# A change to a kernel

A Trainium2 kernel in raw Bass. Each change is traced through the code before it is run; then its result is given, and at the end why.

## The inputs

From the reference program:

~~~python
kernel_name = 'mk_macaron_d1_jaxref_r4_9f0356'
~~~

The reference program's inputs, by name, type and shape:

~~~text
L0_attn_x: float32 [4, 512, 512]
L0_attn_W_qkvz: float32 [512, 12288]
L0_attn_W_ba: float32 [512, 64]
L0_attn_conv_w: float32 [8192, 4]
L0_attn_dt_bias: float32 [32]
L0_attn_A_log: float32 [32]
L0_attn_norm_w: float32 [128]
L0_attn_W_out: float32 [4096, 512]
L0_ffn_gate_cp: float32 [8134]
L0_ffn_up_cp: float32 [8134]
L0_ffn_down_cp: float32 [8134]
~~~

## The kernel

This version passes the check below. Parts that the changes do not touch are left out, as marked.

~~~python
from contextlib import ExitStack
import numpy as np
import concourse.bass as bass
from concourse import mybir
F32 = mybir.dt.float32
F16 = mybir.dt.float16
F32R = mybir.dt.float32r
BF16 = mybir.dt.bfloat16
U8 = mybir.dt.uint8
I32 = mybir.dt.int32
ALU = mybir.AluOpType
ACT = mybir.ActivationFunctionType
P = 128
B, S, H = 4, 512, 512
TOK = B * S
HB = H // P
NK, NV, R = 16, 32, 2
D = 128
CH = S // P
NCH = TOK // P
# ... lines 21 to 23 left out
HEADCOL = 2 * D + 2 * R * D
EPS_LN, EPS_RMS = 1e-5, 1e-6
# ... lines 26 to 38 left out
        self.sem, self.n = sem, 0
    def up(self, ins):
        ins.then_inc(self.sem, 1)
        self.n += 1
        return ins
# ... lines 44 to 47 left out
        came, queue = {}, []
# ... lines 49 to 106 left out
    own = low != high
# ... lines 108 to 111 left out
        at = np.nonzero(own[r])[0]
# ... lines 113 to 120 left out
        at = np.nonzero(own[:, i])[0]
# ... lines 122 to 135 left out
    rows = np.zeros((IB, P), int)
# ... lines 137 to 139 left out
        rows[b] = got
# ... lines 141 to 160 left out
    part = [(20, 20, 20), (20, 20, 20), (20, 20, 20), (16, 24, 24)]
# ... lines 162 to 191 left out
    X = 3 * WINS + WINS + 1 + L
# ... lines 193 to 234 left out
    row, col = i[:, None], i[None, :]
# ... lines 236 to 256 left out
def spline_phase(nc, geo, wts, sums_in, taps_in, phase_in, gpow_in, dpow_in, gmask_in, dmask_in, gsum_in, dsum_in, cst_in):
    X, L, step, part = geo["X"], len(geo["extra"]), geo["step"], geo["part"]
    NG, ND = 2 * IB * SEGS, 4 * X
    UNITS = 8
    with ExitStack() as ctx:
        sems = []
        def sb(name, shape, dt=F32):
            return ctx.enter_context(nc.sbuf_tensor("sp_" + name, shape, dt))
        def sem(name):
            sems.append(ctx.enter_context(nc.semaphore("sp_" + name)))
            return sems[-1]
# ... lines 268 to 275 left out
        own = sb("own", [P, 4 * P])
# ... lines 277 to 296 left out
        with nc.Block() as block:
# ... lines 298 to 316 left out
            def _(dve):
                V = nc.vector
                count = [0]
                def chain(ins):
                    count[0] += 1
                    ins.then_inc(link, 1)
                    dve.wait_ge(link, count[0])
# ... lines 324 to 500 left out
def ffn_phase(nc, tag, geo, x_dram, res_dram, y_dram, cst_in, turn_in, wts, w_dram, w_known, w_in, extra_in, rows=(), rows_in=(), stored=None):
# ... lines 502 to 504 left out
    L = len(extra)
    LOADED, STORED = (16, 16 * len(runs)) if w_known else (16 * len(runs), 64)
    with ExitStack() as ctx:
        sems = []
        def sb(name, shape, dt=F32):
            return ctx.enter_context(nc.sbuf_tensor(tag + name, shape, dt))
        def sem(name):
            sems.append(ctx.enter_context(nc.semaphore(tag + name)))
            return sems[-1]
        ident = sb("ident", [P, P])
        keep = sb("keep", [P, 3])
        half = sb("half", [P, 4])
        xnext = sb("xnext", [P, 4, H])
        stats = sb("stats", [P, 4, 6])
        mv = sb("mv", [P, 4, 2])
        rstd = sb("rstd", [P, 4])
        x_hi = sb("x_hi", [P, 2, HB, 512], F32R)
        x_lo = sb("x_lo", [P, 2, HB, 512], F32R)
# ... lines 523 to 535 left out
        consts_in, half_set, iextra_set = sem("consts_in"), sem("half_set"), sem("iextra_set")
# ... lines 537 to 559 left out
        with nc.Block() as block:
# ... lines 561 to 692 left out
            def _(dve):
                V = nc.vector
                links = Counted(link)
                def chain(ins):
                    links.up(ins)
                    dve.wait_ge(links.sem, links.n)
# ... lines 699 to 747 left out
                        V.tensor_tensor(sg[:, k, :], sg[:, k, :], bank("up", at)[:], ALU.mult).then_inc(prod_done, 1)
# ... lines 749 to 913 left out
PART = HEADCOL // 3
STEPS = 2 * LEVELS
PSTEPS = STEPS - R
# ... lines 917 to 927 stand in the diff
        def sb(name, shape, dt=F32):
            return ctx.enter_context(nc.sbuf_tensor("nm_" + name, shape, dt))
# ... lines 930 to 936 stand in the diff
        resid = sb("resid", [P, NCH - 2 * CH, H])
# ... lines 938 to 945 stand in the diff
        stats = sb("stats", [P, NCH, 6])
        mv = sb("mv", [P, NCH, 2])
        rstd = sb("rstd", [P, NCH])
        shift = sb("shift", [P, NCH])
        normed = sb("normed", [P, 3, H])
        ba = sb("ba", [P, NCH, NK, 2 * R])
# ... lines 952 to 958 stand in the diff
        tail = ctx.enter_context(nc.psum_tensor("nm_tail", [P, 512], F32))
        ident_in, consts_in, x_in = sem("ident_in"), sem("consts_in"), rows_in + [sem(f"x_in{b}") for b in range(2, B)]
        half_set, stats_done, rstd_done, normed_done, turned, xhi_done, xlo_done, split = (
            sem("half_set"), sem("stats_done"), sem("rstd_done"), sem("normed_done"), sem("turned"), sem("xhi_done"), sem("xlo_done"), sem("split"))
        baT_done, baT_copied = sem("baT_done"), sem("baT_copied")
        ba_done, ba_copied, a_done, soft_done, g_done, tail_done, gates_done, link, alink, plink = (
            sem("ba_done"), sem("ba_copied"), sem("a_done"), sem("soft_done"), sem("g_done"), sem("tail_done"),
            sem("gates_done"), sem("link"), sem("alink"), sem("plink"))
# ... lines 967 to 973 stand in the diff
        def chunk(c):
            return rows[c // CH][:, c % CH, :] if c < 2 * CH else resid[:, c - 2 * CH, :]
# ... lines 976 to 979 left out
        with nc.Block() as block:
            @block.sync
            def _(sp):
                xv = x_dram.rearrange("(b c p) h -> b p c h", b=B, p=P)
# ... lines 984 to 1033 stand in the diff
                def chain(ins):
                    count[0] += 1
                    ins.then_inc(link, 1)
                    dve.wait_ge(link, count[0])
# ... lines 1038 to 1042 left out
                for c in range(NCH):
                    dve.wait_ge(x_in[c // CH], 16)
                    chain(nc.vector.bn_stats(stats[:, c, :], chunk(c)))
# ... lines 1046 to 1053 stand in the diff
                    at = slice(i * 8, (i + 1) * 8)
                    dve.wait_ge(ba_copied, i + 1)
                    nc.vector.tensor_tensor(araw[:, :, at], a_raw[:, :, at], per_head(dtb)[:, :, at], ALU.add).then_inc(a_done, 1)
                    dve.wait_ge(exp_b, i + 1)
# ... lines 1058 to 1063 stand in the diff
                dve.wait_ge(mul_done, 1)
                chain(nc.vector.tensor_copy(g_hi[:], expo[:]))
# ... lines 1066 to 1068 left out
            def _(act):
                def copy_ba_T(b):
# ... lines 1071 to 1077 stand in the diff
                        act.wait_ge(turned, c - 2)
                    nc.scalar.activation(normed[:, c % 3, :], chunk(c), ACT.Identity, bias=shift[:, c:c + 1],
                                         scale=rstd[:, c:c + 1]).then_inc(normed_done, 1)
# ... lines 1081 to 1084 left out
                def copy_ba(i):
# ... lines 1086 to 1093 left out
                    nc.scalar.activation(expo[:, :, at], expo[:, :, at], ACT.Exp, scale=-1.0).then_inc(alink, 1)
# ... lines 1095 to 1101 stand in the diff
                    if c >= 9 and c % CH == 1:
# ... lines 1103 to 1119 left out
            def _(pe):
                pe.wait_ge(ident_in, 16)
# ... lines 1122 to 1128 stand in the diff
                    out = ba_T_ps[b % 2][:]
                    for j in range(HB):
# ... lines 1131 to 1144 left out
                for c in range(NCH):
# ... lines 1146 to 1152 left out
                    for j in range(HB):
                        last = nc.tensor.transpose(turn[c % 3][:, j * P:(j + 1) * P], normed[:, c % 3, j * P:(j + 1) * P], ident)
# ... lines 1155 to 1161 stand in the diff
                pe.wait_ge(grown_done, B)
                for q in range(4):
                    last = nc.tensor.transpose(turn[1][:, q * P:(q + 1) * P],
# ... lines 1165 to 1182 stand in the diff
        cv_v = sb("cv_v", [P, 2, R, S])
        cv_z = sb("cv_z", [P, 2, S])
        th = sb("th", [P, 2, S])
# ... lines 1186 to 1188 left out
        scale = sb("scale", [P, 2, CH])
        qe = sb("qe", [P, 2, CH])
        kn = sb("kn", [P, CH, D])
# ... lines 1192 to 1199 stand in the diff
        nllo = sb("nllo", [P, R, S], F16)
        t16 = sb("t16", [P, R, 2, S], F16)
        pm = sb("pm", [P, R, S], F16)
        pml = sb("pml", [P, LEVELS - 1, R, S], F16)
        pm0 = sb("pm0", [P, R, S], F16)
        aqk = sb("aqk", [P, R, S])
        t1, osq = sq, aqk
        kg = sb("kg", [P, R, S - P])
        qg = sb("qg", [P, R, S - P])
        ks = sb("ks", [P, R, CH - 1, D])
# ... lines 1210 to 1217 stand in the diff
        psM = ctx.enter_context(nc.psum_tensor("at_misc", [P, 512], F32))
# ... lines 1219 to 1222 left out
        psU, psY = psT[1][:, 0:R * D], psT[1][:, R * D:2 * R * D]
# ... lines 1224 to 1238 stand in the diff
            return {n: Counted(sems[n]) for n in names if n.startswith(prefix)}
# ... lines 1240 to 1242 left out
        def wait(eng, name, value):
            value += AHEAD.get(name, 0)
            if value > 0:
                eng.wait_ge(sems[name], value)
# ... lines 1247 to 1254 left out
        def grown(t, level):
# ... lines 1256 to 1263 stand in the diff
                    sp.wait_ge(sems["p_kg"], R * unit)
                sp.dma_start(gb[:].rearrange("p r s -> p (r s)"), decay_dram[unit // B:unit // B + 1, unit % B, :].to_broadcast([P, R * S])).then_inc(sems["l_gb"], 16)
            def load_gates(kh):
                if kh > 0:
                    load_taps(sp, conv_w, cw_raw, kh, sems["l_taps"])
                sp.dma_start(gates[kh % 2][:].rearrange("p a c r -> p (a c r)"), gate_dram[kh]).then_inc(sems["l_gates"], 16)
            xv, yv = (t.rearrange("(b c p) h -> b p c h", b=B, p=P) for t in (x_dram, y_dram))
            def load_rows(unit):
                sp.dma_start(rows[unit % 2][:], (xv if unit < B else yv)[unit % B]).then_inc(sems["l_x"], 16)
            def store_rows(unit):
                sp.wait_ge(sems["d_y"], WPROD * (unit + 1))
# ... lines 1275 to 1281 left out
            sp.wait_ge(gates_out, 16)
            load_gates(0)
            sp.wait_ge(decay_out, 16)
# ... lines 1285 to 1293 stand in the diff
                        sp.wait_ge(sems["a_d"], R * CH * first)
# ... lines 1295 to 1311 stand in the diff
            sp.wait_ge(out_done, 16 * UNITS)
# ... lines 1313 to 1598 left out
        def act_pass(act):
            own = counters("a_")
            A = nc.scalar.activation
            for j, has_delta, has_prep, behind, ends in slots():
# ... lines 1603 to 1625 left out
                def tanh_z(u):
                    if has_prep:
                        wait(act, "p_silu", 3 * j + u - 3)
                    elif u == Z0_U:
                        wait(act, "d_silu", j)
# ... lines 1631 to 1637 stand in the diff
                    for c in range(CH):
# ... lines 1639 to 1684 left out
                    own["a_sqo"].up(last)
# ... lines 1686 to 1692 stand in the diff
                if has_delta:
# ... lines 1694 to 1759 left out
        def dve_pass(dve):
            own = counters("d_")
            V = nc.vector
            link = own["d_link"]
            def chain(ins):
                link.up(ins)
                dve.wait_ge(link.sem, link.n)
            for j, has_delta, has_prep, behind, ends in slots():
# ... lines 1768 to 1783 left out
                    own["d_silu"].up(V.scalar_tensor_tensor(conv_out(u), th[:, u % 2, :], 1.0, conv_out(u), ALU.add, ALU.mult))
# ... lines 1785 to 1787 left out
                    own["d_z"].up(V.scalar_tensor_tensor(cv_z[:, u - Z0_U, :], th[:, u % 2, :], 1.0, unit_bank[u][:], ALU.add, ALU.mult))
# ... lines 1789 to 1791 left out
                    own["d_aqk"].up(V.scalar_tensor_tensor(aqk[:, h, :], psM[:], -1.0, e2[:, h, :], ALU.mult, ALU.mult))
                def minus_l(i, h):
# ... lines 1794 to 1801 left out
                                                      ALU.mult, ALU.mult)
# ... lines 1803 to 1815 stand in the diff
                if has_delta:
# ... lines 1817 to 1828 left out
                if behind:
                    for c in range(WPROD):
# ... lines 1831 to 1836 stand in the diff
                        wait(dve, "s_p", PSTEPS * j + s - R + 1)
# ... lines 1838 to 1840 left out
                        mask = cst16[:, C16_LEVEL + (level - 1) * P // 2:C16_LEVEL + level * P // 2].rearrange("p (b m) -> p b m", m=m)
                        own["d_p"].up(V.tensor_tensor(pml[:, level - 1, g].rearrange("p (c b a m) -> p c b a m", c=CH, a=2, m=m)[:, :, :, 0, :],
                                                      psP[:, 0:S // 2].rearrange("p (c b m) -> p c b m", c=CH, m=m),
                                                      mask.unsqueeze(1).to_broadcast([P, CH, P // 2 // m, m]), ALU.mult))
# ... lines 1845 to 1849 left out
                        own["d_e"].up(V.tensor_tensor(pm[:, g].rearrange("p (c t) -> p c t", c=CH), psP[:].rearrange("p (c t) -> p c t", c=CH),
                                                      two16.unsqueeze(1).to_broadcast([P, CH, P]), ALU.add))
# ... lines 1852 to 1881 left out
                        own["d_gate"].up(V.tensor_tensor(gated_of(h), psO[h].rearrange("p (c v) -> p c v", c=CH), gated_of(h), ALU.mult))
# ... lines 1883 to 1890 left out
        def pool_pass(pool):
            own = counters("p_")
            G = nc.gpsimd
            link = own["p_link"]
            def chain(ins):
                link.up(ins)
# ... lines 1897 to 1920 stand in the diff
                def out_scale(of):
                    wait(pool, "a_sqo", R * (of + 1))
                    wait(pool, "a_sq", of)
# ... lines 1924 to 1935 left out
                    own["p_silu"].up(G.tensor_tensor(x, x, th[:, u % 2, :], ALU.add))
# ... lines 1937 to 1964 left out
                if has_prep:
# ... lines 1966 to 1978 left out
                    wait(pool, "a_kn", j)
# ... lines 1980 to 1986 stand in the diff
                    mask_g(1)
# ... lines 1988 to 2032 left out
        with nc.Block() as block:
            @block.sync
            def _(sp):
# ... lines 2036 to 2042 stand in the diff
                for n in names:
                    if n[0] == "p":
                        pool.sem_clear(sems[n])
# ... lines 2046 to 2051 left out
            def _(dve):
# ... lines 2053 to 2055 left out
                for one in spent[0::2]:
                    dve.sem_clear(one)
            @block.tensor
            def _(pe):
# ... lines 2060 to 2072 stand in the diff
        stored, gates_out, decay_out = (outer.enter_context(nc.semaphore(n)) for n in ("stored", "gates_out", "decay_out"))
# ... lines 2074 to 2098 stand in the diff
def kernel(L0_attn_x, L0_attn_W_qkvz, L0_attn_W_ba, L0_attn_conv_w, L0_attn_dt_bias, L0_attn_A_log, L0_attn_norm_w,
# ... lines 2100 to 2104 left out
    def give(name, a):
        arrays[name] = np.ascontiguousarray(a)
        return nc.dram_tensor(name, arrays[name].shape, mybir.dt.from_np(arrays[name].dtype), kind="ExternalInput").ap()
    cst, cst16 = constants()
    geo = ffn_geometry()
    order_in, order_out = geo["order_in"], geo["order_out"]
    x = np.asarray(L0_attn_x).reshape(TOK, H)
    ins = [give("x_in", x[:, order_in]), give("x_res", x[:, order_out]),
           give("w_qkvz", np.asarray(L0_attn_W_qkvz)[order_in]), give("w_ba", np.asarray(L0_attn_W_ba)[order_in])]
# ... lines 2114 to 2116 left out
    X, each = geo["X"], IB * SEGS
# ... lines 2118 to 2129 left out
    spline_in = [give("in_taps", taps), give("in_phase", phase), give("in_gpow", geo["gpow"]), give("in_dpow_in", dpow),
# ... lines 2131 to 2136 stand in the diff
~~~

## The check

Each version is built for the chip and then run in the instruction-level simulator with its race detector on. The run must end, and the outputs must be finite and agree with the reference within bounds. A version can fail by a data race, a semaphore race, a deadlock, NaN or inf, wrong values, a read of memory that it has not written, or a refusal by the build. The simulator fills memory that was never written with NaN and refuses most reads of bytes that still belong to an earlier tile. The race detector takes semaphore waits and drains, with what follows from them, as order. Queue order serves between TensorE's matmuls and transposes, except in the row-tile case below; on another engine it does not order a compute instruction's write after an earlier compute instruction's read, whatever the distance. It also counts as data races, when nothing orders them, two engines on one PSUM bank and 32-partition quadrant, reads included; two matmuls from different row tiles of one tiling mode into one bank and quadrant; and two Pool instructions in which different Q7 cores both read or both write the same 16 partitions, the cores being counted from each operand's start partition. A wait on an engine's compute instruction covers its earlier compute instructions. Most reads of SBUF or PSUM bytes last written under another tensor's name are refused, padding included.

## Change 1, to the kernel above

~~~diff
--- before.py
+++ after.py
@@ -917,11 +917,22 @@
 WPROD = CH
 UNITS = NK * B
 Q_EPS = 64 * D * D * EPS_RMS
+X_EXP, W_EXP, GATED_EXP = 11, 14, -23
+TINY = 2.0 ** -90
+def power_of_two(V, chain, mp, spread, mask, n):
+    chain(V.tensor_reduce(mp[:, 0:n], spread[:, :, 0:n].rearrange("p q n -> p n q"), mybir.AxisListType.X, ALU.max, apply_absolute_value=True))
+    chain(V.tensor_scalar(mp[:, 0:n], mp[:, 0:n], TINY, None, ALU.max))
+    chain(V.tensor_tensor(mp[:, 0:n].bitcast(I32), mp[:, 0:n].bitcast(I32), mask[:, 0:n], ALU.bitwise_and))
+def head_scales(V, chain, tab, mp, rcp, factors):
+    chain(V.reciprocal(rcp[:], mp[:]))
+    V.tensor_tensor(tab[:, 0:4], rcp[:], factors[:, 0:4], ALU.mult)
+    chain(V.tensor_tensor(tab[:, 4:8], mp[:], factors[:, 4:8], ALU.mult))
+    return V.tensor_tensor(tab[:, 7:8], tab[:, 7:8], mp[:, 2:3], ALU.mult)
 def load_taps(sp, conv_w, cw_raw, kh, done):
     sp.dma_start(cw_raw[:, 0, :], conv_w[kh * D + NK * D:(kh + 1) * D + NK * D, :]).then_inc(done, 16)
     sp.dma_start(cw_raw[:, 1, :], conv_w[kh * D:(kh + 1) * D, :]).then_inc(done, 16)
     sp.dma_start(cw_raw[:, 2:4, :], conv_w[kh * (R * D) + 2 * NK * D:(kh + 1) * (R * D) + 2 * NK * D, :].rearrange("(r p) t -> p r t", p=P)).then_inc(done, 16)
-def norm_phase(nc, x_dram, w_ba_in, dt_in, alog_in, cst_in, cst16_in, w_qkvz, conv_w, norm_w, kept, rows, rows_in, stored, all_stored, x_hi, x_lo,
+def norm_phase(nc, x_dram, w_ba_in, dt_in, alog_in, cst_in, cst16_in, w_qkvz, conv_w, norm_w, w_out, mask_in, ba_dram, most_dram, kept, rows, rows_in, stored, all_stored, x_hi, x_lo,
                gate_dram, decay_dram, gates_out, decay_out):
     spent = []
     with ExitStack() as ctx:
@@ -930,7 +941,7 @@
         def sem(name):
             spent.append(ctx.enter_context(nc.semaphore("nm_" + name)))
             return spent[-1]
-        w_hi, w_lo, cw, cw_raw, cst, cst16, nw, sums_r, half = kept
+        w_hi, w_lo, cw, cw_raw, cst, cst16, nw, sums_r, half, raw_w, raw_o, tab, factors, exponent, most, spread, mp, rcp = kept
         ident, incl = (cst[:, a:a + P] for a in (C_ID, C_INCL))
         gates = sb("gates", [P, NK, GATES, NCH, R])
         grown_T = sb("grown_T", [P, 4, P])
@@ -938,8 +949,11 @@
         later = sb("later", [P, P])
         grown = sb("grown", [P, NK, B, R, CH])
         w_ba = sb("w_ba", [P, HB, P])
-        ba_hi = sb("ba_hi", [P, HB, P], F32R)
-        ba_lo = sb("ba_lo", [P, HB, P], F32R)
+        ba_hi = sb("ba_hi", [P, HB, P], F16)
+        ba_lo = sb("ba_lo", [P, HB, P], F16)
+        ba_most = sb("ba_most", [P, 1])
+        ba_spread = sb("ba_spread", [P, P, 1])
+        ba_tab = sb("ba_tab", [P, 2])
         ba_T = sb("ba_T", [2 * NV, 2, S])
         dtb = sb("dtb", [P, NV])
         nega = sb("nega", [P, NV])
@@ -952,7 +966,6 @@
         g_hi = sb("g_hi", [P, NK, NCH, R], F32R)
         araw = sb("araw", [P, NK, NCH, R])
         expo = sb("expo", [P, NK, NCH, R])
-        raws = [sb(f"raw{i}", [P, HB, HEADCOL // 3]) for i in range(3)]
         turn = [ctx.enter_context(nc.psum_tensor(f"nm_turn{i}", [P, 512], F32)) for i in range(3)]
         ba_ps = [ctx.enter_context(nc.psum_tensor(f"nm_ba{i}", [P, 512], F32)) for i in range(2)]
         ba_T_ps = [ctx.enter_context(nc.psum_tensor(f"nm_baT{i}", [P, 512], F32)) for i in range(2)]
@@ -967,7 +980,10 @@
         exp_a, exp_b, mul_done = sem("exp_a"), sem("exp_b"), sem("mul_done")
         head_done, grown_done, grown_turned, grown_copied = (
             sem("head_done"), sem("grown_done"), sem("grown_turned"), sem("grown_copied"))
-        raw_in, taps_in, more_in, w_split = [sem(f"raw_in{i}") for i in range(3)], sem("taps_in"), sem("more_in"), sem("w_split")
+        raw_in, taps_in, more_in, w_split = [sem(f"raw_in{i}") for i in range(4)], sem("taps_in"), sem("more_in"), sem("w_split")
+        ba_in, small_in, factors_set, ba_max, ba_stored, ba_back, ba_scaled, head_max, head_stored, head_back, head_scaled = (
+            sem(n) for n in ("ba_in", "small_in", "factors_set", "ba_max", "ba_stored", "ba_back", "ba_scaled",
+                             "head_max", "head_stored", "head_back", "head_scaled"))
         kind = [gates[:, :, k] for k in range(GATES)]
         b_raw = ba[:, :, :, 0:R].rearrange("p c k r -> p k c r")
         a_raw = ba[:, :, :, R:2 * R].rearrange("p c k r -> p k c r")
@@ -984,50 +1000,73 @@
                 sp.dma_start(cst[:], cst_in[:, 0:C_LATER]).then_inc(ident_in, 16)
                 sp.dma_start(later[:], cst_in[:, C_LATER:C_END]).then_inc(consts_in, 16)
                 sp.wait_ge(half_set, 2)
-                sp.dma_start(w_ba[:, :, 0:2 * NV], w_ba_in.rearrange("(j p) n -> p j n", p=P)).then_inc(consts_in, 16)
+                sp.dma_start(w_ba[:, :, 0:2 * NV], w_ba_in.rearrange("(j p) n -> p j n", p=P)).then_inc(ba_in, 16)
+                sp.dma_start(nw[:], norm_w.rearrange("(p a) -> p a", a=1)).then_inc(small_in, 16)
+                sp.dma_start(exponent[:], mask_in).then_inc(small_in, 16)
                 sp.dma_start(dtb[:], dt_in.partition_broadcast(P)).then_inc(consts_in, 16)
                 sp.dma_start(nega[:], alog_in.partition_broadcast(P)).then_inc(consts_in, 16)
                 sp.dma_start(resid[:, 0:CH, :], xv[2]).then_inc(x_in[2], 16)
                 sp.dma_start(cst16[:], cst16_in).then_inc(more_in, 16)
-                sp.dma_start(nw[:], norm_w.rearrange("(p a) -> p a", a=1)).then_inc(more_in, 16)
+                sp.wait_ge(ba_max, 1)
+                sp.dma_start(ba_dram, ba_most[:]).then_inc(ba_stored, 16)
+                sp.wait_ge(ba_stored, 16)
+                sp.dma_start(ba_spread[:].rearrange("p q n -> p (q n)"), ba_dram.rearrange("q n -> (q n)").partition_broadcast(P)).then_inc(ba_back, 16)
                 sp.wait_ge(stored, all_stored)
                 sp.dma_start(resid[:, CH:2 * CH, :], xv[3]).then_inc(x_in[3], 16)
                 for i in range(3):
-                    sp.dma_start(raws[i][:], w_qkvz[:, i * PART:(i + 1) * PART].rearrange("(j p) n -> p j n", p=P)).then_inc(raw_in[i], 16)
+                    sp.dma_start(raw_w[:, i], w_qkvz[:, i * PART:(i + 1) * PART].rearrange("(j p) n -> p j n", p=P)).then_inc(raw_in[i], 16)
+                sp.dma_start(raw_o[:], w_out[0:R * D, :].rearrange("(r p) n -> p r n", p=P)).then_inc(raw_in[3], 16)
                 load_taps(sp, conv_w, cw_raw, 0, taps_in)
+                sp.wait_ge(head_max, 4)
+                sp.dma_start(most_dram, most[:]).then_inc(head_stored, 16)
+                sp.wait_ge(head_stored, 16)
+                sp.dma_start(spread[:].rearrange("p q n -> p (q n)"), most_dram.rearrange("q n -> (q n)").partition_broadcast(P)).then_inc(head_back, 16)
                 sp.wait_ge(gates_done, 2)
                 sp.wait_ge(g_done, 1)
                 sp.wait_ge(soft_done, 2)
                 sp.dma_start(gate_dram.rearrange("k p f -> p k f"), gates[:].rearrange("p k a c r -> p k (a c r)")).then_inc(gates_out, 16)
                 sp.wait_ge(grown_copied, 1)
                 sp.dma_start(decay_dram.rearrange("k b n -> (k b n)").rearrange("(q p t) -> p q t", p=P, t=P), grown_T[:]).then_inc(decay_out, 16)
-                sp.wait_ge(more_in, 32)
+                sp.wait_ge(more_in, 16)
             @block.gpsimd
             def _(pool):
                 nc.gpsimd.memset(half[:], -0.5).then_inc(half_set, 1)
                 nc.gpsimd.memset(w_ba[:], 0.0).then_inc(half_set, 1)
+                nc.gpsimd.memset(factors[:, 0:3], 2.0 ** W_EXP)
+                nc.gpsimd.memset(factors[:, 4:6], 2.0 ** (-X_EXP - W_EXP))
+                nc.gpsimd.memset(factors[:, 6:7], 2.0 ** (-X_EXP - W_EXP - 1))
+                nc.gpsimd.memset(factors[:, 7:8], 2.0 ** (-X_EXP - 2 * W_EXP - GATED_EXP)).then_inc(factors_set, 1)
                 pool.wait_ge(half_set, 2)
                 for c in range(NCH):
                     pool.wait_ge(stats_done, c + 1)
-                    nc.gpsimd.tensor_scalar(mv[:, c, 1:2], mv[:, c, 1:2], EPS_LN, None, ALU.add).then_inc(plink, 1)
+                    nc.gpsimd.tensor_scalar(mv[:, c, 1:2], mv[:, c, 1:2], EPS_LN, 2.0 ** (-2 * X_EXP), ALU.add, ALU.mult).then_inc(plink, 1)
                     pool.wait_ge(plink, 2 * c + 1)
                     nc.gpsimd.tensor_tensor(rstd[:, c:c + 1], mv[:, c, 1:2], half[:, c:c + 1], ALU.pow).then_inc(plink, 1)
                     pool.wait_ge(plink, 2 * c + 2)
                     nc.gpsimd.tensor_scalar(shift[:, c:c + 1], mv[:, c, 0:1], rstd[:, c:c + 1], -1.0, ALU.mult, ALU.mult).then_inc(rstd_done, 1)
                     if c == 3:
-                        pool.wait_ge(consts_in, 64)
+                        pool.wait_ge(small_in, 32)
+                        nc.gpsimd.tensor_scalar(factors[:, 3:4], nw[:], 2.0 ** W_EXP, None, ALU.mult).then_inc(factors_set, 1)
+                    if c == 7:
+                        pool.wait_ge(ba_scaled, 1)
+                        nc.gpsimd.tensor_scalar(w_ba[:], w_ba[:], ba_tab[:, 0:1], None, ALU.mult).then_inc(split, 1)
+                        pool.wait_ge(split, 1)
                         nc.gpsimd.tensor_copy(ba_hi[:], w_ba[:]).then_inc(split, 1)
-                        pool.wait_ge(split, 1)
+                        pool.wait_ge(split, 2)
                         nc.gpsimd.tensor_tensor(ba_lo[:], w_ba[:], ba_hi[:], ALU.subtract).then_inc(split, 1)
+                pool.wait_ge(consts_in, 48)
                 nc.gpsimd.tensor_copy(sums_r[:], later[:])
+                pool.wait_ge(head_scaled, 1)
                 for i in range(3):
                     at = slice(i * PART, (i + 1) * PART)
-                    pool.wait_ge(raw_in[i], 16)
-                    nc.gpsimd.tensor_copy(w_hi[:, :, at], raws[i][:]).then_inc(w_split, 1)
-                    pool.wait_ge(w_split, i + 1)
-                    nc.gpsimd.tensor_tensor(w_lo[:, :, at], raws[i][:], w_hi[:, :, at], ALU.subtract)
+                    nc.gpsimd.tensor_scalar(raw_w[:, i], raw_w[:, i], tab[:, 0, i:i + 1], None, ALU.mult).then_inc(w_split, 1)
+                    pool.wait_ge(w_split, 2 * i + 1)
+                    nc.gpsimd.tensor_copy(w_hi[:, :, at], raw_w[:, i]).then_inc(w_split, 1)
+                    pool.wait_ge(w_split, 2 * i + 2)
+                    nc.gpsimd.tensor_tensor(w_lo[:, :, at], raw_w[:, i], w_hi[:, :, at], ALU.subtract)
                 pool.wait_ge(taps_in, 48)
-                nc.gpsimd.tensor_copy(cw[0][:], cw_raw[:])
+                for i in range(2):
+                    nc.gpsimd.tensor_scalar(cw[0][:, 2 * i:2 * i + 2, :], cw_raw[:, 2 * i:2 * i + 2, :], tab[:, 0, 4 + i:5 + i], None, ALU.mult)
             @block.vector
             def _(dve):
                 count = [0]
@@ -1046,8 +1085,26 @@
                     nc.vector.bn_aggr(mv[:, c, :], stats[:, c, :]).then_inc(stats_done, 1)
                     if c >= 3:
                         low(c - 3)
+                    if c == 3:
+                        dve.wait_ge(ba_in, 16)
+                        nc.vector.tensor_reduce(ba_most[:], w_ba[:].rearrange("p j n -> p (j n)"), mybir.AxisListType.X, ALU.max,
+                                                apply_absolute_value=True).then_inc(ba_max, 1)
+                    if c == 6:
+                        dve.wait_ge(ba_back, 16)
+                        dve.wait_ge(small_in, 32)
+                        power_of_two(nc.vector, chain, ba_tab[:, 1:2], ba_spread, exponent, 1)
+                        chain(nc.vector.reciprocal(ba_tab[:, 0:1], ba_tab[:, 1:2]))
+                        nc.vector.tensor_scalar(ba_tab[:, 0:1], ba_tab[:, 0:1], 2.0 ** W_EXP, None, ALU.mult)
+                        nc.vector.tensor_scalar(ba_tab[:, 1:2], ba_tab[:, 1:2], 2.0 ** (-X_EXP - W_EXP), None, ALU.mult).then_inc(ba_scaled, 1)
                 for c in range(NCH - 3, NCH):
                     low(c)
+                    dve.wait_ge(raw_in[c - NCH + 3], 16)
+                    nc.vector.tensor_reduce(most[:, c - NCH + 3:c - NCH + 4], raw_w[:, c - NCH + 3].rearrange("p j n -> p (j n)"),
+                                            mybir.AxisListType.X, ALU.max, apply_absolute_value=True).then_inc(head_max, 1)
+                dve.wait_ge(raw_in[3], 16)
+                chain(nc.vector.tensor_reduce(most[:, 3:4], raw_o[:].rearrange("p r n -> p (r n)"), mybir.AxisListType.X, ALU.max,
+                                              apply_absolute_value=True))
+                nc.vector.tensor_scalar(most[:, 3:4], most[:, 3:4], nw[:, 0:1], None, ALU.mult).then_inc(head_max, 1)
                 dve.wait_ge(exp_a, 1)
                 chain(nc.vector.tensor_scalar(nega[:], nega[:], -1.0, None, ALU.mult))
                 for i in range(2):
@@ -1058,6 +1115,11 @@
                     chain(nc.vector.tensor_scalar(kind[2][:, :, at], kind[2][:, :, at], 1.0, None, ALU.add))
                     chain(nc.vector.reciprocal(kind[2][:, :, at], kind[2][:, :, at]))
                     nc.vector.tensor_scalar(kind[1][:, :, at], kind[2][:, :, at], -1.0, None, ALU.mult).then_inc(gates_done, 1)
+                    if i == 0:
+                        dve.wait_ge(head_back, 16)
+                        dve.wait_ge(factors_set, 2)
+                        power_of_two(nc.vector, chain, mp, spread, exponent, 4)
+                        head_scales(nc.vector, chain, tab[:, 0, :], mp, rcp, factors).then_inc(head_scaled, 1)
                 dve.wait_ge(soft_done, 1)
                 chain(nc.vector.scalar_tensor_tensor(flat(expo), flat(araw), 0.0, flat(expo), ALU.max, ALU.add))
                 nc.vector.tensor_tensor(expo[:], expo[:], per_head(nega), ALU.mult).then_inc(mul_done, 1)
@@ -1071,7 +1133,8 @@
                     act.wait_ge(baT_done, b + 1)
                     if b >= 2:
                         act.wait_ge(ba_done, b - 1)
-                    nc.scalar.activation(ba_T[:, b % 2, :], ba_T_ps[b % 2][0:2 * NV, :], ACT.Copy).then_inc(baT_copied, 1)
+                    nc.scalar.activation(ba_T[:, b % 2, :], ba_T_ps[b % 2][0:2 * NV, :], ACT.Copy,
+                                         scale=ba_tab[0:2 * NV, 1:2]).then_inc(baT_copied, 1)
                 def scale(c):
                     act.wait_ge(rstd_done, c + 1)
                     if c >= 3:
@@ -1095,7 +1158,7 @@
                 for c in range(NCH):
                     scale(c)
                     if c == 2:
-                        act.wait_ge(consts_in, 64)
+                        act.wait_ge(consts_in, 48)
                         nc.scalar.activation(nega[:], nega[:], ACT.Exp).then_inc(exp_a, 1)
                     if c >= 1:
                         high(c - 1)
@@ -1122,7 +1185,7 @@
                 def gates_of(b, late=lambda: None):
                     pe.wait_ge(xhi_done, (b + 1) * CH)
                     if b == 0:
-                        pe.wait_ge(split, 2)
+                        pe.wait_ge(split, 3)
                     if b >= 2:
                         pe.wait_ge(baT_copied, b - 1)
                     at = slice(b * S, (b + 1) * S)
@@ -1155,7 +1218,7 @@
                     last.then_inc(turned, 1)
                 gates_of(B - 1, lambda: turn_gates(B - 2))
                 turn_gates(B - 1)
-                pe.wait_ge(consts_in, 64)
+                pe.wait_ge(consts_in, 48)
                 pe.wait_ge(mul_done, 1)
                 nc.tensor.matmul(turn[0][:], incl, flat(expo), start=True, stop=True).then_inc(head_done, 1)
                 nc.tensor.matmul(tail[:], later[:], flat(expo), start=True, stop=True).then_inc(tail_done, 1)
@@ -1165,18 +1228,18 @@
                                                grown[:].rearrange("p k b r c -> p (k b r c)")[:, q * P:(q + 1) * P], ident)
                 last.then_inc(grown_turned, 1)
     return spent
-def attn_phase(nc, w_qkvz, conv_w, w_out, kept, x_dram, rows, x_hi, x_lo, gate_dram, decay_dram, gates_out, decay_out, spent, y_dram):
+def attn_phase(nc, w_qkvz, conv_w, w_out, most_dram, kept, x_dram, rows, x_hi, x_lo, gate_dram, decay_dram, gates_out, decay_out, spent, y_dram):
     with ExitStack() as ctx:
         def sb(name, shape, dt=F32):
             return ctx.enter_context(nc.sbuf_tensor("at_" + name, shape, dt))
         def sem(name):
             return ctx.enter_context(nc.semaphore("at_" + name))
-        w_hi, w_lo, cw, cw_raw, cst, cst16, nw, sums_r, half = kept
+        w_hi, w_lo, cw, cw_raw, cst, cst16, nw, sums_r, half, raw_w, raw_o, tab, factors, exponent, most, spread, mp, rcp = kept
         ident, incl = (cst[:, a:a + P] for a in (C_ID, C_INCL))
         ident16, two16 = (cst16[:, a:a + P] for a in (0, C16_TWO))
-        wo_hi = sb("wo_hi", [P, R, H], F32R)
-        wo_lo = sb("wo_lo", [P, R, H], F32R)
-        gt_hi = sb("gt_hi", [P, R, S], F32R)
+        wo_hi = sb("wo_hi", [P, R, H], F16)
+        wo_lo = sb("wo_lo", [P, R, H], F16)
+        gt_hi = sb("gt_hi", [P, R, S], F16)
         gates = [sb(f"gates{i}", [P, GATES, NCH, R]) for i in range(2)]
         cv_k = sb("cv_k", [P, S])
         cv_q = sb("cv_q", [P, S])
@@ -1192,8 +1255,6 @@
         knT = sb("knT", [P, S])
         e2 = sb("e2", [P, R, S])
         gb = sb("gb", [P, R, S])
-        raw = sb("raw", [P, R, S])
-        raw_w = raw[:].rearrange("p r s -> p (r s)").rearrange("p (j n) -> p j n", j=HB)
         dcy = sb("dcy", [P, R, CH])
         nl = sb("nl", [P, R, S])
         nlhi = sb("nlhi", [P, R, S], F16)
@@ -1210,8 +1271,8 @@
         squared = nlhi[:].rearrange("p r s -> p (r s)").bitcast(F32)
         flat = t16[:].rearrange("p r a t -> p (r a t)").bitcast(F32)
         state, vp, delta = (flat[:, a:a + R * D].rearrange("p (h v) -> p h v", h=R) for a in (0, S, S + R * D))
-        gt_lo = sb("gt_lo", [P, R, S], F32R)
-        gm = gt_lo[:].rearrange("p r s -> p (r s)").rearrange("p (k c t) -> p k c t", k=2, c=CH)
+        gt_lo = sb("gt_lo", [P, R, S], F16)
+        gm = sb("gm", [P, 2, CH, P], F32R)
         sso = sb("sso", [P, R, CH])
         fr = sb("fr", [P, R, CH])
         psA = [ctx.enter_context(nc.psum_tensor(f"at_proj{i}", [P, 512], F32)) for i in range(2)]
@@ -1224,15 +1285,15 @@
         psO = [psT[1][:, 512:1024], psP[:]]
         unit_bank = [psA[i] for i in (0, 1, 0, 1, 0, 1)]
         out_bank = psM
-        pml_set, out_done = sem("pml_set"), sem("out_done")
-        names = ["l_taps", "l_wo", "l_gates", "l_gb", "l_kq", "l_v", "l_z", "l_x",
+        pml_set, out_done, most_stored = sem("pml_set"), sem("out_done"), sem("most_stored")
+        names = ["l_taps", "l_wo", "l_gates", "l_gb", "l_kq", "l_v", "l_z", "l_x", "l_most",
                  "s_proj", "s_z", "s_qtr", "s_ktr", "s_dg", "s_g", "s_kq", "s_p", "s_t", "s_e", "s_t1", "s_v", "s_y", "s_u", "s_o", "s_gtr", "s_w",
                  "a_tap", "a_th", "a_thz", "a_ssk", "a_sq", "a_kn", "a_knT", "a_ex", "a_hi", "a_half", "a_t", "a_t1", "a_v", "a_d", "a_sqo", "a_gt",
-                 "d_conv", "d_silu", "d_z", "d_nl", "d_aqk", "d_p", "d_e", "d_s", "d_gate", "d_lo", "d_y", "d_link",
+                 "d_conv", "d_silu", "d_z", "d_nl", "d_aqk", "d_p", "d_e", "d_s", "d_gate", "d_lo", "d_y", "d_max", "d_tab", "d_link",
                  "p_w", "p_wo", "p_z", "p_gt", "p_silu", "p_gm", "p_ex", "p_diag", "p_t0", "p_lo", "p_dcy", "p_kg", "p_qg", "p_ks", "p_rk", "p_fr", "p_link"]
         sems = {n: sem(n) for n in names}
         AHEAD = {"s_proj": 4, "s_qtr": 1, "s_ktr": 2, "s_dg": R, "a_tap": 4, "a_th": 4, "a_ssk": 1, "a_sq": 1, "a_kn": 1, "a_knT": 1, "a_ex": R,
-                 "d_conv": 4, "d_silu": 1, "p_silu": 3, "p_gm": R, "p_ex": R, "l_x": -32, "l_kq": -16, "l_v": -16, "l_z": -16, "l_taps": -48, "p_w": -2, "p_z": -1, "p_rk": 1}
+                 "d_conv": 4, "d_silu": 1, "p_silu": 3, "p_gm": R, "p_ex": R, "l_x": -32, "l_kq": -16, "l_v": -16, "l_z": -16, "l_wo": -16, "l_most": -16, "d_tab": -1, "l_taps": -48, "p_w": -2, "p_z": -1, "p_rk": 1}
         def slots():
             return [(j, j >= 0, j < UNITS - 1, j > 0, j == UNITS - 1) for j in range(-1, UNITS)]
         def counters(prefix):
@@ -1256,8 +1317,8 @@
             m = 1 << level
             flat = t[:]
             return bass.AP(flat.tensor, flat.offset, [flat.ap[0], [S + m, 2], [2 * m, S // (2 * m)], [1, m]])
-        def load_part(sp, kh, part, name, raw):
-            sp.dma_start(raw, w_qkvz[:, kh * HEADCOL + part * PART:kh * HEADCOL + (part + 1) * PART].rearrange("(j p) n -> p j n", p=P)).then_inc(sems[name], 16)
+        def load_part(sp, kh, part, name):
+            sp.dma_start(raw_w[:, part], w_qkvz[:, kh * HEADCOL + part * PART:kh * HEADCOL + (part + 1) * PART].rearrange("(j p) n -> p j n", p=P)).then_inc(sems[name], 16)
         def sp_pass(sp):
             def load_decays(unit):
                 if unit > 0:
@@ -1285,9 +1346,6 @@
             load_decays(0)
             for kh in range(NK):
                 first = kh * B
-                if kh > 0:
-                    sp.wait_ge(sems["p_z"], kh)
-                sp.dma_start(raw[:], w_out[kh * (R * D):(kh + 1) * (R * D), :].rearrange("(r p) n -> p r n", p=P)).then_inc(sems["l_wo"], 16)
                 load_decays(first + 1)
                 if kh + 1 < NK:
                     if kh > 0:
@@ -1295,17 +1353,24 @@
                     load_gates(kh + 1)
                 next_rows(first)
                 if kh + 1 < NK:
+                    if kh > 0:
+                        sp.wait_ge(sems["p_w"], 2 * kh)
+                        sp.wait_ge(sems["p_z"], kh)
+                    load_part(sp, kh + 1, 0, "l_kq")
+                    load_part(sp, kh + 1, 1, "l_v")
+                    load_part(sp, kh + 1, 2, "l_z")
                     sp.wait_ge(sems["p_wo"], R * (kh + 1))
-                    load_part(sp, kh + 1, 0, "l_kq", raw_w)
+                    sp.dma_start(raw_o[:], w_out[(kh + 1) * (R * D):(kh + 2) * (R * D), :].rearrange("(r p) n -> p r n", p=P)).then_inc(sems["l_wo"], 16)
                 load_decays(first + 2)
                 next_rows(first + 1)
+                if kh + 1 < NK:
+                    sp.wait_ge(sems["d_max"], 4 * (kh + 1))
+                    sp.dma_start(most_dram, most[:]).then_inc(most_stored, 16)
+                    sp.wait_ge(most_stored, 16 * (kh + 1))
+                    sp.dma_start(spread[:].rearrange("p q n -> p (q n)"), most_dram.rearrange("q n -> (q n)").partition_broadcast(P)).then_inc(sems["l_most"], 16)
                 load_decays(first + 3)
                 next_rows(first + 2)
                 if kh + 1 < NK:
-                    sp.wait_ge(sems["p_w"], 2 * kh + 1)
-                    load_part(sp, kh + 1, 1, "l_v", raw_w)
-                    sp.wait_ge(sems["p_w"], 2 * kh + 2)
-                    load_part(sp, kh + 1, 2, "l_z", raw_w)
                     load_decays(first + B)
                 next_rows(first + 3)
             store_rows(UNITS - 1)
@@ -1631,7 +1696,7 @@
                     else:
                         wait(act, "p_silu", 3 * j)
                     wait(act, "s_z", 2 * j + u - 3)
-                    own["a_thz"].up(A(th[:, u % 2, :], unit_bank[u][:], ACT.Tanh, scale=0.5))
+                    own["a_thz"].up(A(th[:, u % 2, :], unit_bank[u][:], ACT.Tanh, scale=tab[:, kh % 2, 6:7]))
                 def square_q():
                     wait(act, "s_qtr", j + 1)
                     wait(act, "p_fr", j)
@@ -1686,7 +1751,7 @@
                 def gated(of, h):
                     wait(act, "s_w", WPROD * of)
                     wait(act, "s_gtr", R * of + h + 1)
-                    own["a_gt"].up(A(gt_hi[:, h, :], out_bank[:], ACT.Copy, scale=nw[:, 0:1]))
+                    own["a_gt"].up(A(gt_hi[:, h, :], out_bank[:], ACT.Copy, scale=2.0 ** GATED_EXP))
                 steps = {s: [] for s in range(R, STEPS + 1)}
                 if has_prep and not has_delta:
                     steps[2].append(lambda: tap(K_U))
@@ -1803,13 +1868,27 @@
                     own["d_nl"].up(last)
                 def low(h, of):
                     wait(dve, "a_gt", R * of + h + 1)
-                    wait(dve, "s_dg", R * j if has_prep else R * (j - 1))
-                    own["d_lo"].up(V.scalar_tensor_tensor(gt_lo[:, h, :], out_bank[:], nw[:, 0:1], gt_hi[:, h, :], ALU.mult, ALU.subtract))
+                    own["d_lo"].up(V.scalar_tensor_tensor(gt_lo[:, h, :], out_bank[:], 2.0 ** GATED_EXP, gt_hi[:, h, :], ALU.mult, ALU.subtract))
                 def out_add(c, of):
                     wait(dve, "s_w", WPROD * of + c + 1)
                     wait(dve, "l_x", 16 * (of + 1))
                     row = rows[of % 2][:, c, :]
-                    own["d_y"].up(V.tensor_tensor(row, out_bank[:], row, ALU.add))
+                    own["d_y"].up(V.scalar_tensor_tensor(row, out_bank[:], tab[:, of // B % 2, 7:8], row, ALU.mult, ALU.add))
+                def largest(i):
+                    new = j // B + 1
+                    wait(dve, ("l_kq", "l_v", "l_z", "l_wo")[i], 16 * (new + 1))
+                    if i < 3:
+                        own["d_max"].up(V.tensor_reduce(most[:, i:i + 1], raw_w[:, i].rearrange("p j n -> p (j n)"), mybir.AxisListType.X, ALU.max,
+                                                        apply_absolute_value=True))
+                    else:
+                        chain(V.tensor_reduce(most[:, 3:4], raw_o[:].rearrange("p r n -> p (r n)"), mybir.AxisListType.X, ALU.max,
+                                              apply_absolute_value=True))
+                        own["d_max"].up(V.tensor_scalar(most[:, 3:4], most[:, 3:4], nw[:, 0:1], None, ALU.mult))
+                def next_scales():
+                    new = j // B + 1
+                    wait(dve, "l_most", 16 * (new + 1))
+                    power_of_two(V, chain, mp, spread, exponent, 4)
+                    own["d_tab"].up(head_scales(V, chain, tab[:, new % 2, :], mp, rcp, factors))
                 steps = {s: [] for s in range(STEPS)}
                 if has_prep and has_delta:
                     steps[2].append(lambda: conv(K_U, (3,)))
@@ -1831,6 +1910,12 @@
                         steps[7 + c + c // (WPROD - 1)].append(lambda c=c: out_add(c, j - 1))
                 if has_delta:
                     steps[12].append(lambda: silu_z(Z0_U))
+                if has_delta and j // B + 1 < NK:
+                    if j % B == 1:
+                        for i, s in enumerate((4, 9, 10, 13)):
+                            steps[s].append(lambda i=i: largest(i))
+                    if j % B == 2:
+                        steps[4].append(next_scales)
                 for s in range(R, STEPS):
                     if has_delta:
                         g, level = s % R, s // R
@@ -1897,24 +1982,28 @@
                 pool.wait_ge(link.sem, link.n)
             def split_part(kh, part, hbs=range(HB)):
                 wait(pool, ("l_kq", "l_v", "l_z")[part], 16 * (kh + 1))
+                wait(pool, "d_tab", kh + 1)
                 if part < 2:
                     wait(pool, "l_taps", 48 * (kh + 1))
                     wait(pool, "s_proj", 4 * (kh * B - 2) + 2 + 2 * part)
                     if hbs[0] == 0:
-                        G.tensor_copy(cw[kh % 2][:, 2 * part:2 * part + 2, :], cw_raw[:, 2 * part:2 * part + 2, :])
+                        G.tensor_scalar(cw[kh % 2][:, 2 * part:2 * part + 2, :], cw_raw[:, 2 * part:2 * part + 2, :], tab[:, kh % 2, 4 + part:5 + part], None, ALU.mult)
                 else:
                     wait(pool, "s_z", 2 * B * kh)
                 at = slice(part * PART, (part + 1) * PART)
                 part_rows = slice(hbs[0], hbs[-1] + 1)
-                chain(G.tensor_copy(w_hi[:, part_rows, at], raw_w[:, part_rows]))
-                ins = G.tensor_tensor(w_lo[:, part_rows, at], raw_w[:, part_rows], w_hi[:, part_rows, at], ALU.subtract)
+                raw = raw_w[:, part, part_rows]
+                chain(G.tensor_scalar(raw, raw, tab[:, kh % 2, part:part + 1], None, ALU.mult))
+                chain(G.tensor_copy(w_hi[:, part_rows, at], raw))
+                ins = G.tensor_tensor(w_lo[:, part_rows, at], raw, w_hi[:, part_rows, at], ALU.subtract)
                 if hbs[-1] == HB - 1:
                     own["p_w" if part < 2 else "p_z"].up(ins)
             def split_wo(kh, h):
                 wait(pool, "l_wo", 16 * (kh + 1))
                 wait(pool, "s_w", WPROD * kh * B)
-                chain(G.tensor_copy(wo_hi[:, h], raw[:, h]))
-                own["p_wo"].up(G.tensor_tensor(wo_lo[:, h], raw[:, h], wo_hi[:, h], ALU.subtract))
+                chain(G.tensor_scalar(raw_o[:, h], raw_o[:, h], tab[:, kh % 2, 3:4], None, ALU.mult))
+                chain(G.tensor_copy(wo_hi[:, h], raw_o[:, h]))
+                own["p_wo"].up(G.tensor_tensor(wo_lo[:, h], raw_o[:, h], wo_hi[:, h], ALU.subtract))
             for j, has_delta, has_prep, behind, ends in slots():
                 nxt, kh = (j + 1) % 2, j // B
                 gcur, b_at = gates_of(j)
@@ -1980,7 +2069,6 @@
                     chain(G.tensor_scalar(rr[:], ss[:], EPS_RMS, None, ALU.add))
                     chain(G.tensor_tensor(rr[:], rr[:], half[:, 0:CH], ALU.pow))
                     own["p_rk"].up(G.tensor_tensor(scale[:, nxt, :], rr[:], cst[:, C_KSC:C_KSC + CH], ALU.mult))
-                    wait(pool, "s_w", WPROD * j)
                     mask_g(0)
                     if j % B == B - 2 and kh + 1 < NK:
                         split_part(kh + 1, 0, range(HB // 2, HB))
@@ -2036,7 +2124,7 @@
                 for n in names:
                     if n[0] == "l":
                         sp.sem_clear(sems[n])
-                for one in spent[1::2] + [pml_set, out_done]:
+                for one in spent[1::2] + [pml_set, out_done, most_stored]:
                     sp.sem_clear(one)
             @block.gpsimd
             def _(pool):
@@ -2060,13 +2148,14 @@
                 for n in names:
                     if n[0] == "s":
                         pe.sem_clear(sems[n])
-def macaron(nc, geo, x_in, x_res, w_qkvz, w_ba, conv_w, dt_bias, a_log, norm_w, w_out, spline_in, turn_in, cst_in, cst16_in, y):
+def macaron(nc, geo, x_in, x_res, w_qkvz, w_ba, conv_w, dt_bias, a_log, norm_w, w_out, spline_in, turn_in, cst_in, cst16_in, mask_in, y):
     def dram(name, shape):
         return nc.dram_tensor(name, shape, F32).ap()
     w_dram = dram("ffn_weights", (P, WTS))
     x1, x2 = dram("x1", (TOK, H)), dram("x2", (TOK, H))
     gate_dram = dram("gates", (NK, P, GATES * NCH * R))
     decay_dram = dram("decays", (NK, B, R * S))
+    ba_dram, most_dram = dram("ba_largest", (P, 1)), dram("head_largest", (P, 4))
     with ExitStack() as outer:
         sums_in = outer.enter_context(nc.semaphore("sums_in"))
         w_in = [outer.enter_context(nc.semaphore(f"w_in{g}")) for g in range(5)]
@@ -2074,25 +2163,27 @@
         rows_in = [outer.enter_context(nc.semaphore(f"rows_in{b}")) for b in range(2)]
         rows = [outer.enter_context(nc.sbuf_tensor(f"rows{b}", [P, CH, H], F32)) for b in range(2)]
         extra_in = [[outer.enter_context(nc.semaphore(f"extra_in{f}{c}")) for c in range(4)] for f in range(2)]
-        phases(nc, geo, x_in, x_res, w_qkvz, w_ba, conv_w, dt_bias, a_log, norm_w, w_out, spline_in, turn_in, cst_in, cst16_in, y,
-               w_dram, x1, x2, gate_dram, decay_dram, sums_in, w_in, extra_in, rows, rows_in, stored, gates_out, decay_out)
-def phases(nc, geo, x_in, x_res, w_qkvz, w_ba, conv_w, dt_bias, a_log, norm_w, w_out, spline_in, turn_in, cst_in, cst16_in, y,
-           w_dram, x1, x2, gate_dram, decay_dram, sums_in, w_in, extra_in, rows, rows_in, stored, gates_out, decay_out):
+        phases(nc, geo, x_in, x_res, w_qkvz, w_ba, conv_w, dt_bias, a_log, norm_w, w_out, spline_in, turn_in, cst_in, cst16_in, mask_in, y,
+               w_dram, x1, x2, gate_dram, decay_dram, ba_dram, most_dram, sums_in, w_in, extra_in, rows, rows_in, stored, gates_out, decay_out)
+def phases(nc, geo, x_in, x_res, w_qkvz, w_ba, conv_w, dt_bias, a_log, norm_w, w_out, spline_in, turn_in, cst_in, cst16_in, mask_in, y,
+           w_dram, x1, x2, gate_dram, decay_dram, ba_dram, most_dram, sums_in, w_in, extra_in, rows, rows_in, stored, gates_out, decay_out):
     with ExitStack() as ctx:
         wts = ctx.enter_context(nc.sbuf_tensor("ffn_w", [P, WTS], F32R))
         spline_phase(nc, geo, wts, sums_in, *spline_in, cst_in)
         ffn_phase(nc, "f1_", geo, x_in, x_res, x1, cst_in, turn_in, wts, w_dram, True, w_in, extra_in[0], rows, rows_in, stored)
     with ExitStack() as ctx:
-        x_hi = ctx.enter_context(nc.sbuf_tensor("x_hi", [P, HB, TOK], F32R))
-        x_lo = ctx.enter_context(nc.sbuf_tensor("x_lo", [P, HB, TOK], F32R))
+        x_hi = ctx.enter_context(nc.sbuf_tensor("x_hi", [P, HB, TOK], F16))
+        x_lo = ctx.enter_context(nc.sbuf_tensor("x_lo", [P, HB, TOK], F16))
         def sb(name, shape, dt=F32):
             return ctx.enter_context(nc.sbuf_tensor("at_" + name, shape, dt))
-        kept = (sb("w_hi", [P, HB, HEADCOL], F32R), sb("w_lo", [P, HB, HEADCOL], F32R), [sb(f"cw{i}", [P, 4, 4]) for i in range(2)],
+        kept = (sb("w_hi", [P, HB, HEADCOL], F16), sb("w_lo", [P, HB, HEADCOL], F16), [sb(f"cw{i}", [P, 4, 4]) for i in range(2)],
                 sb("cw_raw", [P, 4, 4]), sb("cst", [P, C_LATER]), sb("cst16", [P, C16_END], F16), sb("nw", [P, 1]),
-                sb("sums_r", [P, P], F32R), sb("half", [P, NCH]))
-        spent = norm_phase(nc, x1, w_ba, dt_bias, a_log, cst_in, cst16_in, w_qkvz, conv_w, norm_w, kept, rows, rows_in, stored,
+                sb("sums_r", [P, P], F32R), sb("half", [P, NCH]), sb("raw_w", [P, 3, HB, PART]), sb("raw_o", [P, R, H]),
+                sb("tab", [P, 2, 8]), sb("factors", [P, 8]), sb("exponent", [P, 4], I32), sb("most", [P, 4]), sb("spread", [P, P, 4]),
+                sb("mp", [P, 4]), sb("rcp", [P, 4]))
+        spent = norm_phase(nc, x1, w_ba, dt_bias, a_log, cst_in, cst16_in, w_qkvz, conv_w, norm_w, w_out, mask_in, ba_dram, most_dram, kept, rows, rows_in, stored,
                    16 * len(geo["runs"]) * (TOK // 512), x_hi, x_lo, gate_dram, decay_dram, gates_out, decay_out)
-        attn_phase(nc, w_qkvz, conv_w, w_out, kept, x1, rows, x_hi, x_lo, gate_dram, decay_dram, gates_out, decay_out, spent, x2)
+        attn_phase(nc, w_qkvz, conv_w, w_out, most_dram, kept, x1, rows, x_hi, x_lo, gate_dram, decay_dram, gates_out, decay_out, spent, x2)
     with ExitStack() as ctx:
         wts = ctx.enter_context(nc.sbuf_tensor("ffn2_w", [P, WTS], F32R))
         ffn_phase(nc, "f2_", geo, x2, x2, y, cst_in, turn_in, wts, w_dram, False, w_in, extra_in[1])
@@ -2131,6 +2222,7 @@
                  give("in_gmask_in", geo["gmask"].reshape(P, 4 * 512)), give("in_dmask_in", geo["dmask"].reshape(P, IB * P)),
                  give("in_gsum", np.concatenate([high, gsum - high], 1)), give("in_dsum", geo["dsum"].reshape(P, IB * P))]
     y = nc.dram_tensor("y", (TOK, H), F32, kind="ExternalOutput").ap()
-    macaron(nc, geo, *ins, spline_in, give("sum_turn", geo["turn"]), give("cst", cst), give("cst16", cst16), y)
+    macaron(nc, geo, *ins, spline_in, give("sum_turn", geo["turn"]), give("cst", cst), give("cst16", cst16),
+            give("exponent_bits", np.full((P, 4), 0x7F800000, np.int32)), y)
     r = run_bass_kernel_spmd(nc, [arrays], core_ids=[0])
     return r.results[0]["y"][:, np.argsort(order_out)].reshape(B, S, H)
~~~

### Trace

1. Hunks in order.
 - Helpers `power_of_two`, `head_scales` and the exponent constants are added.
 - The norm phase gets F16 `ba_hi`/`ba_lo`, `ba_most`, `ba_spread` and `ba_tab`. `raws` gives way to a kept `raw_w`, and eleven semaphores plus a fourth `raw_in` appear.
 - `consts_in` falls from 64 to 48, `split` rises to 3, and `more_in` is 16.
 - `mv` is scaled by 2^-22, maxima go through DRAM and back, and weights are scaled in place before the split.
 - The attention phase gets F16 `wo`, `gt`, `w` and `x`, and its own `gm`. `raw_w` has three parts and `raw_o` is separate. `l_wo` now starts at the second head, and `l_most`, `d_max`, `d_tab` and `most_stored` are new.
 - `tab` scales feed tanh, taps, splits and `out_add`. Among the waits that go are `s_dg` in `low`, and `s_w` before `mask_g(0)`.
 - The input `exponent_bits` is added.

2. Norm counts. Three DMAs still raise `consts_in` (`later`, `dtb`, `nega`), giving 48, and every printed wait says 48. `w_ba` raises `ba_in` to 16; `nw` and `exponent` raise `small_in` to 32. `factors_set` receives one increment after the memsets and one at c == 3, so 2 is reached. `split` gets scale, hi, lo = 3. `w_split` inside the loop is awaited at 2i+1 and 2i+2, for i = 2 that is 5 and 6, with two increments a trip. `head_max` gets three from the trips c = 13, 14, 15 and one from `raw_o`, and SP waits for 4. All counts agree.

3. Does the norm phase lock up? SP waits `ba_max`, raised by DVE at c == 3, after the row loads DVE needs so far. DVE at c == 6 first does `low(3)`, then waits `ba_back`, which SP issues without waiting on `stored`. Pool at c == 7 waits `stats_done` 8 and `ba_scaled`. Stats 8 needs only `low(3)`, hence transpose 3 and ACT's high of 3. PE's `gates_of(0)` waits `xhi_done` 4 and then `split` 3, so it stands after transpose 3. Its exact trip is left out, but nothing Pool needs by c == 7 requires a later transpose. `head_scaled` at i == 0 needs `head_back`, issued after `head_max` 4, which DVE raises before the i loop. No cycle is visible.

4. Same-engine order in the helpers. `power_of_two` chains each of its three steps. In `head_scales`, `tab[:, 0:4]` is unchained but the chained `tab[:, 4:8]` covers it, and the final multiply of `tab[:, 7:8]` follows that chain. In the `ba` branch the reciprocal is chained, so rewriting `ba_tab[:, 1:2]` comes after its read. ACT reads `ba_tab[0:2 * NV, 1:2]` after `baT_done`, which PE gives after `split` 3, which Pool gives after `ba_scaled`. The last `tab` write by `d_tab` is read by `out_add` on the same DVE; Pool has waited `d_tab` before splitting the new head, PE before `s_w` has waited Pool, and DVE waits `s_w`. That is real order, not queue order.

5. Scales. `rstd` becomes 2^11 times larger. The largest normalised value with 512 columns is about 22.6, so 46,300, below the F16 limit. Masking keeps only the exponent, so mp ≤ max < 2mp and the scaled weight stays below 2^15. Taps get mp·2^-25, tanh mp·2^-26. The gated value carries 2^25/mp_z · 2^-23, and `wo` carries nw·2^14/mp_o. The inverse is mp_z·mp_o·2^-16, and factor 7 is 2^(-11-28+23) = 2^-16. The part indices (0 kq, 1 v, 2 z, 3 out) match the taps: 0:2 use `tab` 4, and 2:4 use `tab` 5. A gated value of some thousands fits F16 for ordinary data. A negative `nw` is handled by the second absolute maximum.

6. The attention counters with AHEAD. `split_wo(0)` waits 16 - 16 = 0, and norm loaded `raw_o`, so that is right. `largest` for new = 1 waits 32 - 16 = 16, the first load; for new = 15 it waits 240, the fifteenth. `l_most` for new = 1 waits 16. `d_tab` for the split of head 1 waits 2 - 1 = 1, the first `next_scales`. SP waits `d_max` 4(kh+1), and four are raised per head. `most_stored` is one DMA per head.

7. Buffer reuse. `raw_w` for head kh+1 is loaded after `p_w` 2kh and `p_z` kh, the splits of all earlier heads; `raw_o` after `p_wo` R(kh+1). Pool scales in place only behind `d_tab`, itself behind all four maxima. `most` is rewritten after `l_kq`, which SP issues after the previous `most_stored`. `spread` is rewritten after `d_max`, raised by DVE after the chained read. The next `most_dram` store follows the previous `l_most` through DVE. The `tab` slot overwritten belongs to kh-1: ACT's last tanh there is covered by `a_thz` that DVE awaited, Pool's reads by the `p_` waits behind `l_kq`.

8. Attention deadlock? Slot first+1, step 4: `largest(0)` needs `l_kq`, which SP issues after `next_rows(first)` and before the `p_wo` wait. Step 13 needs `l_wo`; the split of `wo` must precede `out_add` at steps 7 to 11 anyway. SP then waits `d_max`, and `next_scales` comes at step 4 of slot first+2. Does Pool need `d_tab` too early? The split of part 0 for head 1 waits `s_proj` 4·2+2+4 = 14, projections of unit 3, finished in slot 2. So the split belongs to slot 2, the slot of `next_scales`. The place of its first half is left out; whether DVE's steps 2 to 4 need Pool work behind it cannot be read.

9. The removed waits. `low` lost `s_dg` because `gm` no longer aliases `gt_lo`. Reuse of `gt_lo` is held by `a_gt`, which ACT raises after `s_w` WPROD·of. The removed `s_w` before `mask_g(0)` had the same purpose, but it could also have guarded `gm` against PE's reads for the unit before. Pool reaches that place through `ss` of the new unit, which by name rests on ACT after PE's key transposes of that unit, later in PE's order than the preceding slot's `gm` products. The `ss` wait itself is left out, so this closes only in part.

10. Legality and space. The Trainium skill lets VectorE and ScalarE read PSUM, and each new `scalar_tensor_tensor` has one PSUM tensor. Pool's new operands are all SBUF. F16 meets F16 in each visible hi/lo pair. `x` frees 32 KiB, `w` 12 KiB, `wo` and `gt` 8 KiB; about 22 KiB return as `raw_w`, `raw_o`, `spread` and `gm`. Whether `kh` is bound in `act_pass` is in left-out lines.

11. Weighing. No printed line yields a fault. The riskiest new access is Pool's in-place scaling of `raw_w` beside DVE's maxima, closed by `wait(pool, "d_tab", kh + 1)`. Remaining doubt lies in the removed `s_w` wait and the position of the first half split. The forecast is a pass.

Verdict before the run: it passes the check (chance of passing: 73 in 100).

### Result

The version failed with a data race.

~~~text
RaceCondition: Single-core race (core 0)
WRITE(at_cv_k) without proper synchronization with prior op READ(nm_gates) that updates gates_out to 16, but this WRITE only waited on gates_out >= 0. The prior op is SDMA packets on HWDGE queue of SP (qSPDynamicHW) engines 0,1,2,3,4,5,6,7,8,9,10,11,12,13,14,15 (#95 on engine 0).
Prior Instruction I-3439 :  SP DMACopy wait:S[nm_soft_done]>=2 out=[dt.float32@gates_set:[[160, 128], [20480, 16], [1, 160]]] in=[dt.float32@nm_gates_set:[[2560, 128], [160, 16], [1, 160]]] queue=qSPDynamicHW mode=Copy oob_is_err=True cce_op=AluOpType.bypass single_packet=False ant_dge_precooked=True  update:S[gates_out]+=16
Current Instruction I-10490 : ACT Activation wait:S[at_s_proj]>=1 out=[dt.float32@at_cv_k_set:[[512, 128], [1, 512]]] in=[dt.float32@at_proj0_set:[[512, 128], [1, 512]], 0, dt.float32@at_cw0_set+3:[[16, 128], [1, 1]], 0] func=ActivationFunctionType.Copy  update:S[at_a_tap]++1
~~~

## Trying a fix

ACT's write of `at_cv_k`, having waited `at_s_proj` 1, is unordered against SP's store that reads `nm_gates` and raises `gates_out` to 16. Both phases allocate from the same base. `nm_gates` takes 2560 floats, bytes 0 to 10240; `grown_T` follows to 12288. `wo_hi`, `wo_lo`, `gt_hi` formerly filled 12288 bytes. As F16 they take 6144, `gates` 1280, so `cv_k` starts at 7424 and `cv_q`, `cv_v` cover `grown_T`. The F16 allocations set this off. `split_wo(0)` now waits `l_wo` 0, but Pool itself waits for `gates_out` and `decay_out` before it. In the attention phase SP and Pool wait for these stores; ACT does not before this write. All engines need both completions before reusing the bytes; waiting in the norm phase's SP, beside `more_in`, serves every one through the block's end.

~~~diff
--- before.py
+++ after.py
@@ -1029,4 +1029,6 @@
                 sp.dma_start(decay_dram.rearrange("k b n -> (k b n)").rearrange("(q p t) -> p q t", p=P, t=P), grown_T[:]).then_inc(decay_out, 16)
                 sp.wait_ge(more_in, 16)
+                sp.wait_ge(gates_out, 16)
+                sp.wait_ge(decay_out, 16)
             @block.gpsimd
             def _(pool):
~~~

Both stores are already issued when SP waits, so no deadlock arises, and no count or space changes. The end of the block, on which `cst16` already relies through `more_in`, then orders ACT's `cv_k`, `cv_q`, `cv_v` and Pool's `wo_hi` behind the reads. The main risk is a fault in the attention phase that this early race hid: the removed `s_w` wait before `mask_g(0)`, the position of the first half split, or a value bound. A pass is likelier than not. Chance of passing: 73 in 100.

The patched version passed the check.

The patched version passed, though it was not run on a chip. The two waits cure the fault: both stores finish before any engine enters the attention block. That gives up their overlap with its start, also for TensorE, whose first projection writes only PSUM. The run does not test the two waits apart; by the offsets the `decay_out` wait is needed too, though the writes of `cv_q` and `cv_v` and their waits stand in left-out lines. The faults the forecast feared in the left-out lines did not show.

## Why change 1 failed

`nm_` and `at_` tensors are opened one after the other above the same kept tensors, so they reuse SBUF bytes. Before the change the two `gates` came after 12288 bytes of F32R tensors, so `cv_k` began at 13568, past both `nm_gates` and `grown_T`. Only `wo_hi`, `wo_lo` and `gt_hi` lay over those two. `split_wo(0)` was safe: Pool itself waits for `gates_out` and `decay_out` before it, and the load of `raw` that it also waited for was issued by SP after its waits for `gates_out` and `decay_out`. Placement protected ACT's early write; no semaphore did.

The first projection needs only weights and `x` already in SBUF, so it can run while the stores still read. The end of the norm block orders what its engines finished, but not a DMA in flight that none of them waited for. The deciding rule, an unordered write against a DMA read, comes from the message. The Trainium skill makes the completion semaphore a DMA's ordering, so a chip could store overwritten gates: a real hazard, not run there.

The trace in hindsight. Step 7 is titled buffer reuse but treats only reuse inside one phase, and step 10 counts freed bytes ("`wo` and `gt` 8 KiB") as a space matter only. No step asked which `nm_` bytes each `at_` tensor lands on after the shrinkage, or who still reads them. To pass over this is to take phase teardown as ordering everything, a DMA in flight included. So step 11's "No printed line yields a fault" is false, and the doubts it names are not where the fault lay; the patched version passed with both left as they were.

The printed allocation order and shapes suffice: `cv_k` falls to offset 6144 + 256·`GATES`, while `gates` and then `grown_T`, both sources of SP DMAs at the very end of the norm block, start at 0. With `GATES` of at least 3 (`kind[2]` is used) they reach 2048·`GATES` + 2048, beyond that offset, so at least one of them is hit. The norm block's SP ended on `more_in`, not on `gates_out` or `decay_out`.

Step 6 is right in arithmetic. The remaining counts and byte totals hold.

To carry over. When a change resizes, adds, removes or reorders tensors in a phase that reuses an earlier phase's SBUF, or takes away a wait there, recompute the offsets and check each early-written tensor against the sources and destinations of DMAs the earlier phase leaves in flight, with the semaphore its writer really waits on.
